# Earlier issue of the Scalar engine's share of the one-hot marks: id broadcast on the Tensor engine and distance/mark pair on the Scalar engine moved to the first half of each find step

A Trainium2 kernel in raw Bass, reviewed for correctness before it was run.

## The reference

~~~python
import numpy as np
import jax
import jax.numpy as jnp
def _softmax(x, axis=-1):
    return jax.nn.softmax(x, axis=axis)
def _gelu(x):
    return jax.nn.gelu(x, approximate=True)
def _silu(x):
    return jax.nn.silu(x)
def _sigmoid(x):
    return jax.nn.sigmoid(x)
def _layernorm(x, axis=-1, eps=1e-05):
    m = jnp.mean(x, axis=axis, keepdims=True)
    v = jnp.var(x, axis=axis, keepdims=True)
    return (x - m) / jnp.sqrt(v + eps)
def _scatter_add(tgt, idx, src, axis=0):
    return tgt.at[idx].add(src)
def _segment_sum(src, seg, n):
    return jax.ops.segment_sum(src, seg, n)
kernel_name = 'mk_dlrm_tower_d1_rec_r8_637d7f'
def setup_inputs(seed: int=0):
    np.random.seed(seed)
    _w = jnp.asarray
    def _rec_inputs():
        import jax
        import jax.numpy as jnp
        _tk = jax.random.key(seed)
        dense_ctx = jax.random.normal(jax.random.fold_in(_tk, 190), (512, 16), jnp.float32)
        ids = jnp.stack([jax.random.randint(jax.random.fold_in(_tk, 200 + f), (512,), 0, v, jnp.int32) for f, v in enumerate([1250, 1000, 1000, 1250, 12500, 12500, 1250, 125000, 1000, 12500, 1250, 1250, 1000, 1250, 12500, 1000, 12500, 1000, 1000, 1250, 1250, 12500, 1000, 1000, 1250, 1000, 12500])], axis=1)
        tbl_0 = 0.05 * jax.random.normal(jax.random.fold_in(_tk, 500 + 0), (1250, 128), jnp.float32)
        tbl_1 = 0.05 * jax.random.normal(jax.random.fold_in(_tk, 500 + 1), (1000, 128), jnp.float32)
        tbl_2 = 0.05 * jax.random.normal(jax.random.fold_in(_tk, 500 + 2), (1000, 128), jnp.float32)
        tbl_3 = 0.05 * jax.random.normal(jax.random.fold_in(_tk, 500 + 3), (1250, 128), jnp.float32)
        tbl_4 = 0.05 * jax.random.normal(jax.random.fold_in(_tk, 500 + 4), (12500, 128), jnp.float32)
        tbl_5 = 0.05 * jax.random.normal(jax.random.fold_in(_tk, 500 + 5), (12500, 128), jnp.float32)
        tbl_6 = 0.05 * jax.random.normal(jax.random.fold_in(_tk, 500 + 6), (1250, 128), jnp.float32)
        tbl_7 = 0.05 * jax.random.normal(jax.random.fold_in(_tk, 500 + 7), (125000, 128), jnp.float32)
        tbl_8 = 0.05 * jax.random.normal(jax.random.fold_in(_tk, 500 + 8), (1000, 128), jnp.float32)
        tbl_9 = 0.05 * jax.random.normal(jax.random.fold_in(_tk, 500 + 9), (12500, 128), jnp.float32)
        tbl_10 = 0.05 * jax.random.normal(jax.random.fold_in(_tk, 500 + 10), (1250, 128), jnp.float32)
        tbl_11 = 0.05 * jax.random.normal(jax.random.fold_in(_tk, 500 + 11), (1250, 128), jnp.float32)
        tbl_12 = 0.05 * jax.random.normal(jax.random.fold_in(_tk, 500 + 12), (1000, 128), jnp.float32)
        tbl_13 = 0.05 * jax.random.normal(jax.random.fold_in(_tk, 500 + 13), (1250, 128), jnp.float32)
        tbl_14 = 0.05 * jax.random.normal(jax.random.fold_in(_tk, 500 + 14), (12500, 128), jnp.float32)
        tbl_15 = 0.05 * jax.random.normal(jax.random.fold_in(_tk, 500 + 15), (1000, 128), jnp.float32)
        tbl_16 = 0.05 * jax.random.normal(jax.random.fold_in(_tk, 500 + 16), (12500, 128), jnp.float32)
        tbl_17 = 0.05 * jax.random.normal(jax.random.fold_in(_tk, 500 + 17), (1000, 128), jnp.float32)
        tbl_18 = 0.05 * jax.random.normal(jax.random.fold_in(_tk, 500 + 18), (1000, 128), jnp.float32)
        tbl_19 = 0.05 * jax.random.normal(jax.random.fold_in(_tk, 500 + 19), (1250, 128), jnp.float32)
        tbl_20 = 0.05 * jax.random.normal(jax.random.fold_in(_tk, 500 + 20), (1250, 128), jnp.float32)
        tbl_21 = 0.05 * jax.random.normal(jax.random.fold_in(_tk, 500 + 21), (12500, 128), jnp.float32)
        tbl_22 = 0.05 * jax.random.normal(jax.random.fold_in(_tk, 500 + 22), (1000, 128), jnp.float32)
        tbl_23 = 0.05 * jax.random.normal(jax.random.fold_in(_tk, 500 + 23), (1000, 128), jnp.float32)
        tbl_24 = 0.05 * jax.random.normal(jax.random.fold_in(_tk, 500 + 24), (1250, 128), jnp.float32)
        tbl_25 = 0.05 * jax.random.normal(jax.random.fold_in(_tk, 500 + 25), (1000, 128), jnp.float32)
        tbl_26 = 0.05 * jax.random.normal(jax.random.fold_in(_tk, 500 + 26), (12500, 128), jnp.float32)
        _rk = jax.random.fold_in(_tk, 7)
        W_top1 = 0.0521996 * jax.random.normal(jax.random.fold_in(_tk, 801), (367, 512), jnp.float32)
        W_top2 = 0.0441942 * jax.random.normal(jax.random.fold_in(_tk, 802), (512, 256), jnp.float32)
        W_top3 = 0.0625 * jax.random.normal(jax.random.fold_in(_tk, 803), (256, 1), jnp.float32)
        b_top1 = jnp.zeros((512,), jnp.float32)
        b_top2 = jnp.zeros((256,), jnp.float32)
        return (dense_ctx, ids, tbl_0, tbl_1, tbl_2, tbl_3, tbl_4, tbl_5, tbl_6, tbl_7, tbl_8, tbl_9, tbl_10, tbl_11, tbl_12, tbl_13, tbl_14, tbl_15, tbl_16, tbl_17, tbl_18, tbl_19, tbl_20, tbl_21, tbl_22, tbl_23, tbl_24, tbl_25, tbl_26, W_top1, b_top1, W_top2, b_top2, W_top3)
    dense_ctx, ids, tbl_0, tbl_1, tbl_2, tbl_3, tbl_4, tbl_5, tbl_6, tbl_7, tbl_8, tbl_9, tbl_10, tbl_11, tbl_12, tbl_13, tbl_14, tbl_15, tbl_16, tbl_17, tbl_18, tbl_19, tbl_20, tbl_21, tbl_22, tbl_23, tbl_24, tbl_25, tbl_26, W_top1, b_top1, W_top2, b_top2, W_top3 = _rec_inputs()
    def _L0_rec_setup():
        import jax, jax.numpy as jnp
        import numpy as np
        key = jax.random.key(seed)
        B, F, D = (2048, 27, 128)
        inputs = jax.random.normal(key, (B, F, D), dtype=jnp.float32)
        return {'inputs': inputs, 'num_feas': F}
    _L0_rec_all = _L0_rec_setup()
    _L0_rec_in = {k: v for k, v in _L0_rec_all.items() if k in ()}
    del _L0_rec_all
    return {'dense_ctx': dense_ctx, 'ids': ids, 'tbl_0': tbl_0, 'tbl_1': tbl_1, 'tbl_2': tbl_2, 'tbl_3': tbl_3, 'tbl_4': tbl_4, 'tbl_5': tbl_5, 'tbl_6': tbl_6, 'tbl_7': tbl_7, 'tbl_8': tbl_8, 'tbl_9': tbl_9, 'tbl_10': tbl_10, 'tbl_11': tbl_11, 'tbl_12': tbl_12, 'tbl_13': tbl_13, 'tbl_14': tbl_14, 'tbl_15': tbl_15, 'tbl_16': tbl_16, 'tbl_17': tbl_17, 'tbl_18': tbl_18, 'tbl_19': tbl_19, 'tbl_20': tbl_20, 'tbl_21': tbl_21, 'tbl_22': tbl_22, 'tbl_23': tbl_23, 'tbl_24': tbl_24, 'tbl_25': tbl_25, 'tbl_26': tbl_26, 'W_top1': W_top1, 'b_top1': b_top1, 'W_top2': W_top2, 'b_top2': b_top2, 'W_top3': W_top3}
def reference(dense_ctx, ids, tbl_0, tbl_1, tbl_2, tbl_3, tbl_4, tbl_5, tbl_6, tbl_7, tbl_8, tbl_9, tbl_10, tbl_11, tbl_12, tbl_13, tbl_14, tbl_15, tbl_16, tbl_17, tbl_18, tbl_19, tbl_20, tbl_21, tbl_22, tbl_23, tbl_24, tbl_25, tbl_26, W_top1, b_top1, W_top2, b_top2, W_top3):
    import jax
    import jax.numpy as jnp
    def _L0_rec_ref(inputs, num_feas):
        import jax, jax.numpy as jnp
        import numpy as np
        dot_products = jnp.einsum('bnd,bmd->bnm', inputs, inputs)
        r, c = np.tril_indices(num_feas, k=-1)
        flat_interactions = dot_products[:, c, r]
        return flat_interactions
    e = jnp.stack([tbl_0[ids[:, 0]], tbl_1[ids[:, 1]], tbl_2[ids[:, 2]], tbl_3[ids[:, 3]], tbl_4[ids[:, 4]], tbl_5[ids[:, 5]], tbl_6[ids[:, 6]], tbl_7[ids[:, 7]], tbl_8[ids[:, 8]], tbl_9[ids[:, 9]], tbl_10[ids[:, 10]], tbl_11[ids[:, 11]], tbl_12[ids[:, 12]], tbl_13[ids[:, 13]], tbl_14[ids[:, 14]], tbl_15[ids[:, 15]], tbl_16[ids[:, 16]], tbl_17[ids[:, 17]], tbl_18[ids[:, 18]], tbl_19[ids[:, 19]], tbl_20[ids[:, 20]], tbl_21[ids[:, 21]], tbl_22[ids[:, 22]], tbl_23[ids[:, 23]], tbl_24[ids[:, 24]], tbl_25[ids[:, 25]], tbl_26[ids[:, 26]]], axis=1)
    z = _L0_rec_ref(e, 27)
    z = z.reshape(z.shape[0], -1)
    h = jnp.concatenate([z, dense_ctx], axis=1)
    h = jnp.maximum(h @ W_top1 + b_top1, 0.0)
    h = jnp.maximum(h @ W_top2 + b_top2, 0.0)
    y = h @ W_top3
    return y
_drawn_inputs = setup_inputs
def setup_inputs(seed=0):
    import zlib
    import numpy as np
    out = dict(_drawn_inputs(seed))
    spreads = {'b_top1': (0.0, 0.1), 'b_top2': (0.0, 0.1)}
    factors = {}
    for name, (base, spread) in spreads.items():
        noise = np.random.default_rng([zlib.crc32(name.encode()), seed]).standard_normal(out[name].shape)
        drawn = base * np.exp(spread * noise) if base else spread * noise
        out[name] = jnp.asarray(drawn.astype(out[name].dtype))
    for name, factor in factors.items():
        out[name] = (out[name] * factor).astype(out[name].dtype)
    return out
~~~

## The kernel before

This version passed the check below.

~~~python
from contextlib import ExitStack
import concourse.bass as bass
from concourse import mybir
F32 = mybir.dt.float32
F32R = mybir.dt.float32r
I32 = mybir.dt.int32
ALU = mybir.AluOpType
ACT = mybir.ActivationFunctionType
B, F, D = 512, 27, 128
DENSE, H1, H2 = 16, 512, 256
P = 128
STRIP = 32
BANK = 512
M1, M2 = H1 // P, H2 // P
TILES = [(b, P) for b in range(0, B, P)]
TP = 125
TP_EVEN = TP // 16 * 16
FOUND = [(1, 0, 8), (2, 0, 8), (8, 0, 8), (12, 0, 8), (15, 0, 8), (17, 0, 8),
         (18, 128, 8), (22, 128, 8), (23, 128, 8), (25, 128, 8), (0, 128, 10), (3, 128, 10)]
JOBS = [(s0, B - s0) for _, s0, _ in FOUND]
CHUNKS = [c for _, _, c in FOUND]
MOST = max(CHUNKS)
NEEDED = [len([1 for s0, _ in JOBS if s0 <= b0]) for b0, _ in TILES]
MARK_SIZE = 1024
def chunks(n):
    return 1 << (MARK_SIZE // n).bit_length() - 1
UNITS = [(j, c, c + chunks(n)) for j, (_, n) in enumerate(JOBS) for c in range(0, CHUNKS[j], chunks(n))]
def units_of(j):
    return [u for u in UNITS if u[0] == j]
HALF = [units_of(j)[(len(units_of(j)) + 1) // 2][1] for j in range(len(JOBS))]
def chunks_in(j, h):
    return (0, HALF[j]) if h == 0 else (HALF[j], CHUNKS[j])
def units_in(j, h):
    return [u for u in units_of(j) if (u[1] >= HALF[j]) == bool(h)]
HELPED = 12
BY_ACT = [u for u in UNITS if u[0] < HELPED and u[2] == CHUNKS[u[0]]]
BY_DVE = [u for u in UNITS if u not in BY_ACT]
MB = 8
MARK_BUFS, RAW_BUFS, SPLIT_BUFS, ROW_BUFS = MB, 3, 3, 2
def through(units, j):
    return len([u for u in units if u[0] <= j])
def highs(j, h):
    return h + 1 if j == 0 else j + 2
PLACES = [f for f in range(F) if f not in [x for x, _, _ in FOUND]] + [f for f, _, _ in FOUND[::-1]]
def place_of(j):
    return F - 1 - j
N_GATHERED = [F - n for n in NEEDED]
SLOTS = max(N_GATHERED)
AT_ID = [sum(N_GATHERED[:i]) for i in range(len(TILES))]
PER_BANK = BANK // P
F_PITCH = -(-F // PER_BANK) * PER_BANK
GROUPS = [[range(g, min(g + PER_BANK, ng)) for g in range(0, ng, PER_BANK)] for ng in N_GATHERED]
RING_BANKS = 3
K_STEPS = (F - 1) // 2
PAIRS = F * K_STEPS
BLOCKS = -(-(PAIRS + DENSE) // P)
PAIRS_IN = [min(P, PAIRS - c * P) for c in range(BLOCKS)]
K_IN = [min(P, PAIRS + DENSE - c * P) for c in range(BLOCKS)]
DENSE_AT = PAIRS_IN[-1]
PART_BLOCKS = [[0], list(range(1, BLOCKS))]
EARLY = P // K_STEPS + 1
MIDDLE = EARLY + (F - EARLY) // 2
WARM_FIRST = 8
WARM_SECOND = 6
GRAM_PARTS = 4
def steps():
    turns = [[("turn", i, g) for g in range(len(GROUPS[i]))] for i in range(len(TILES))]
    halves = [("find", j, h) for j in range(NEEDED[0], len(JOBS)) for h in range(2)]
    def gram(i, between):
        out = []
        for q in range(GRAM_PARTS):
            out += [("gram", i, q)] + between[q]
        return out
    def l1(i):
        return [("l1", i, m) for m in range(M1)]
    def l2(i):
        return [("l2", i, m) for m in range(M2)]
    order = []
    for j in range(NEEDED[0]):
        order += [("find", j, 0), ("find", j, 1)] + turns[0][j:j + 1]
    order += turns[0][NEEDED[0]:]
    h, t = halves, turns[1]
    order += gram(0, [h[0:1], h[1:2], h[2:3], h[3:4]])
    order += t[0:1] + h[4:6] + [("pairs", 0, 0), ("pairs", 0, 1)] + t[1:2] + l1(0) + h[6:8] + t[2:3] + h[8:10] + t[3:4]
    order += h[10:]
    t = turns[2]
    order += gram(1, [[("l2", 0, 0)], [("l2", 0, 1)], [], t[0:1]])
    order += [("l3", 0)] + t[1:2] + [("pairs", 1, 0), ("pairs", 1, 1)] + l1(1) + t[2:3] + l2(1) + t[3:] + [("l3", 1)]
    t = turns[3]
    order += gram(2, [[], t[0:1], [], t[1:2]])
    order += [("pairs", 2, 0), ("pairs", 2, 1)] + l1(2) + t[2:3] + l2(2) + [("l3", 2)] + t[3:]
    order += gram(3, [[], [], [], []])
    order += [("pairs", 3, 0), ("pairs", 3, 1)] + l1(3) + l2(3) + [("l3", 3)]
    return order
STEPS = steps()
RING = [s for s in STEPS if s[0] != "gram" and s[:1] + s[2:] != ("find", 1)]
FIRST_RING = len([s for s in STEPS[:STEPS.index(("gram", 0, 0))] if s in RING])
MOVED = [s for s in RING if s[0] in ("find", "turn")]
TURNS = [s for s in STEPS if s[0] == "turn"]
LAST_OF = [max(e for e, s in enumerate(MOVED)
               if (s[1] == i if s[0] == "turn" else JOBS[s[1]][0] <= TILES[i][0])) for i in range(len(TILES))]
def marks_order():
    made, used, before = 0, 0, []
    for s in STEPS:
        n = min(len(UNITS), used + MARK_BUFS)
        before.append(UNITS[made:n])
        made = max(made, n)
        if s[0] == "find":
            used += len(units_in(s[1], s[2]))
    return before
def build(nc, ids, found_ids, tables, w1, w2, small, denseT, out):
    ctx = ExitStack()
    with ctx:
        def sb(name, shape, dt=F32):
            return ctx.enter_context(nc.sbuf_tensor(name, shape, dt))
        def pb(name, shape):
            return ctx.enter_context(nc.psum_tensor(name, shape, F32))
        def sem(name):
            return ctx.enter_context(nc.semaphore(name))
        ids_sb = sb("ids_sb", [P, sum(N_GATHERED)], I32)
        rows = sb("rows", [P, ROW_BUFS, SLOTS, D])
        rowsT = sb("rowsT", [P, B, F_PITCH])
        rowsT_f = rowsT[:, :, :].rearrange("p b f -> p f b")
        raw = sb("raw", [TP, RAW_BUFS, MOST * D])
        high = sb("high", [TP, SPLIT_BUFS, MOST * D], F32R)
        low = sb("low", [TP, SPLIT_BUFS, MOST * D], F32R)
        fids = sb("fids", [len(FOUND), B], I32)
        fids_r = sb("fids_r", [P, B], F32R)
        pick = sb("pick", [P, len(FOUND), P], F32R)
        row_no_i = {c: sb(f"row_no_i{c}", [P, c], I32) for c in sorted(set(CHUNKS))}
        row_no = {c: sb(f"row_no{c}", [P, c]) for c in sorted(set(CHUNKS))}
        away = sb("away", [TP, MARK_SIZE])
        marks = sb("marks", [TP, MARK_BUFS, MARK_SIZE], F32R)
        gram = sb("gram", [P, F + K_STEPS, STRIP])
        pairs = sb("pairs", [P, F, K_STEPS])
        pairs_flat = pairs[:, :, :].rearrange("p a k -> p (a k)")
        zT = sb("zT", [P, BLOCKS, B])
        w1_sb = sb("w1_sb", [P, BLOCKS, H1])
        w2_sb = sb("w2_sb", [P, M1, H2])
        small_sb = sb("small_sb", [P, M1 + M2 + M2])
        b1_sb, b2_sb, w3_sb = small_sb[:, 0:M1], small_sb[:, M1:M1 + M2], small_sb[:, M1 + M2:]
        h1T = sb("h1T", [P, M1, P])
        h2T = sb("h2T", [P, M2, P])
        y_sb = sb("y_sb", [1, B])
        ident = sb("ident", [P, P])
        ring = pb("ring", [P, RING_BANKS, BANK])
        ids_ps = pb("ids_ps", [P, 2, BANK])
        ids_too = pb("ids_too", [P, BANK])
        gram_ps = pb("gram_ps", [P, STRIP, STRIP])
        ids_in = sem("ids_in")
        fids_in = sem("fids_in")
        first_half_in = [sem(f"first_half_in{h}") for h in range(2)]
        raw_in = [sem(f"raw_in{r}") for r in range(RAW_BUFS)]
        w1_in = sem("w1_in")
        w2_in = sem("w2_in")
        small_in = sem("small_in")
        dense_in = sem("dense_in")
        ident_zero = sem("ident_zero")
        ident_ready = sem("ident_ready")
        row_no_made = sem("row_no_made")
        row_no_ready = sem("row_no_ready")
        gram_cleared = sem("gram_cleared")
        pick_ready = sem("pick_ready")
        fids_cleared = sem("fids_cleared")
        fids_ready = sem("fids_ready")
        row_in = [[sem(f"row_in{r}_{s}") for s in range(SLOTS)] for r in range(ROW_BUFS)]
        high_ready = sem("high_ready")
        low_ready = sem("low_ready")
        spread = sem("spread")
        spread_too = sem("spread_too")
        marked = sem("marked")
        marked_too = sem("marked_too")
        away_ready = sem("away_ready")
        marks_used = sem("marks_used")
        turned = sem("turned")
        taken = sem("taken")
        products = sem("products")
        regrouped = sem("regrouped")
        repeated = sem("repeated")
        early_ready = sem("early_ready")
        middle_ready = sem("middle_ready")
        late_ready = sem("late_ready")
        paired = sem("paired")
        z_ready = sem("z_ready")
        l1_done = sem("l1_done")
        h1_ready = sem("h1_ready")
        l2_done = sem("l2_done")
        h2_ready = sem("h2_ready")
        l3_done = sem("l3_done")
        y_ready = sem("y_ready")
        out_done = sem("out_done")
        def ring_bank(step):
            if step[0] == "find":
                step = step[:2] + (0,)
            e = RING.index(step)
            if e >= FIRST_RING:
                return ring[:, e % RING_BANKS, :]
            at = e % (RING_BANKS + 2)
            if at < RING_BANKS:
                return ring[:, at, :]
            at = (at - RING_BANKS) * STRIP // 2
            return gram_ps[:, at:at + STRIP // 2, :].rearrange("p g j -> p (g j)")
        def mark_of(unit, c):
            n = JOBS[unit[0]][1]
            return marks[:, UNITS.index(unit) % MARK_BUFS, (c - unit[1]) * n:(c - unit[1] + 1) * n]
        def marks_of(unit):
            j, c0, c1 = unit
            return marks[:, UNITS.index(unit) % MARK_BUFS, 0:(c1 - c0) * JOBS[j][1]].rearrange(
                "p (c b) -> p c b", c=c1 - c0)
        def window(n, a0, a1):
            flat = gram[0:n, :, :].rearrange("p j i -> p (j i)")
            start = flat[:, (a0 + 1) * STRIP + a0:]
            return bass.AP(start.tensor, start.offset,
                           [list(start.ap[0]), [STRIP + 1, a1 - a0], [STRIP, K_STEPS]])
        block = ctx.enter_context(nc.Block())
        @block.sync
        def _(sp):
            sp.dma_start(ids_sb[:, :], ids).then_inc(ids_in, 16)
            sp.dma_start(fids[:, :], found_ids).then_inc(fids_in, 16)
            for k, (f, _, c) in enumerate(FOUND):
                if k >= RAW_BUFS:
                    sp.wait_ge(low_ready, 2 * (k - RAW_BUFS + 1))
                whole = tables[f].rearrange("(p r) d -> p (r d)", r=c)
                if k == 0:
                    for h in range(2):
                        d0, d1 = (x * D for x in chunks_in(k, h))
                        for p0, p1 in ((0, TP_EVEN), (TP_EVEN, TP)):
                            sp.dma_start(raw[p0:p1, k, d0:d1], whole[p0:p1, d0:d1]).then_inc(first_half_in[h], 16)
                else:
                    for p0, p1 in ((0, TP_EVEN), (TP_EVEN, TP)):
                        sp.dma_start(raw[p0:p1, k % RAW_BUFS, 0:c * D],
                                     whole[p0:p1, :]).then_inc(raw_in[k % RAW_BUFS], 16)
                if k == 1:
                    sp.dma_start(small_sb[:, :], small).then_inc(small_in, 16)
                if k == 4:
                    sp.dma_start(zT[DENSE_AT:DENSE_AT + DENSE, BLOCKS - 1, :], denseT).then_inc(dense_in, 16)
                if 4 <= k < 4 + BLOCKS:
                    c = k - 4
                    whole_16 = K_IN[c] // 16 * 16
                    for p0, p1 in ((0, whole_16), (whole_16, K_IN[c])):
                        if p1 > p0:
                            sp.dma_start(w1_sb[p0:p1, c, :], w1[c * P + p0:c * P + p1, :]).then_inc(w1_in, 16)
                if k == 4 + BLOCKS:
                    sp.dma_start(w2_sb[:, :, :], w2.rearrange("(m p) n -> p m n", p=P)).then_inc(w2_in, 16)
            sp.wait_ge(y_ready, len(TILES))
            sp.dma_start(out, y_sb[:, :]).then_inc(out_done, 16)
            sp.wait_ge(out_done, 16)
        @block.gpsimd
        def _(pool):
            nc.gpsimd.memset(ident[:, :], 0.0).then_inc(ident_zero, 1)
            pool.wait_ge(ident_zero, 1)
            nc.gpsimd.affine_select(out=ident[:, :], in_=ident[:, :], compare_op=ALU.not_equal, fill=1.0,
                                    base=0, pattern=[[-1, P]], channel_multiplier=1).then_inc(ident_ready, 1)
            for c in row_no_i:
                nc.gpsimd.iota(row_no_i[c][:, :], pattern=[[1, c]], base=0,
                               channel_multiplier=c).then_inc(row_no_made, 1)
            for i, (_, n) in enumerate(TILES):
                if i == 0:
                    pool.wait_ge(ids_in, 16)
                for s in range(N_GATHERED[i]):
                    if i >= ROW_BUFS and s % PER_BANK == 0:
                        pool.wait_ge(turned, TURNS.index(("turn", i - ROW_BUFS, s // PER_BANK)) + 1)
                    nc.gpsimd.indirect_dma_start(
                        out=rows[0:n, i % ROW_BUFS, s, :], out_offset=None, in_=tables[PLACES[s]],
                        in_offset=bass.IndirectOffsetOnAxis(ap=ids_sb[0:n, AT_ID[i] + s:AT_ID[i] + s + 1], axis=0),
                    ).then_inc(row_in[i % ROW_BUFS][s], 16)
        @block.tensor
        def _(pe):
            def use_ring(step):
                at = RING.index(step)
                held = [s for s in RING[:at] if ring_bank(s) == ring_bank(step)]
                if held:
                    kind, i, *part = held[-1]
                    if kind == "pairs":
                        pe.wait_ge(z_ready, 2 * i + part[0] + 1)
                    elif kind == "l1":
                        pe.wait_ge(h1_ready, M1 * i + part[0] + 1)
                    elif kind == "l2":
                        pe.wait_ge(h2_ready, M2 * i + part[0] + 1)
                    elif kind == "l3":
                        pe.wait_ge(y_ready, i + 1)
                    else:
                        pe.wait_ge(taken, MOVED.index(held[-1]) + 1)
                return ring_bank(step)
            def spread_ids(j):
                b0, n = JOBS[j]
                if j >= 2:
                    pe.wait_ge(marked, through(BY_DVE, j - 2))
                nc.tensor.matmul(ids_ps[:, j % 2, 0:n], pick[:, j, :], fids_r[:, b0:b0 + n],
                                 start=True, stop=True).then_inc(spread, 1)
            def spread_ids_too(j):
                b0, n = JOBS[j]
                if j >= 1:
                    pe.wait_ge(away_ready, j)
                nc.tensor.matmul(ids_too[:, 0:n], pick[:, j, :], fids_r[:, b0:b0 + n],
                                 start=True, stop=True).then_inc(spread_too, 1)
            def warm(times, bank):
                for _ in range(times):
                    nc.tensor.matmul(bank[:, 0:P], ident[:, :], ident[:, :], start=True, stop=True)
            pe.wait_ge(ident_ready, 1)
            warm(WARM_FIRST, ring[:, 0, :])
            pe.wait_ge(fids_ready, 1)
            pe.wait_ge(pick_ready, 1)
            spread_ids(0)
            spread_ids_too(0)
            spread_ids(1)
            warm(WARM_SECOND, ring[:, 0, :])
            pe.wait_ge(gram_cleared, 1)
            for step in STEPS:
                kind, i = step[:2]
                if kind == "find":
                    _, n = JOBS[i]
                    half = step[2]
                    bank = use_ring(step) if half == 0 else ring_bank(step)
                    pe.wait_ge(low_ready, 2 * i + half + 1)
                    for unit in units_in(i, half):
                        _, c0, c1 = unit
                        if c1 == CHUNKS[i] and i + 2 < len(JOBS):
                            spread_ids(i + 2)
                        if c1 == CHUNKS[i] and i + 1 < HELPED:
                            spread_ids_too(i + 1)
                        if unit in BY_ACT:
                            pe.wait_ge(marked_too, BY_ACT.index(unit) + 1)
                        else:
                            pe.wait_ge(marked, BY_DVE.index(unit) + 1)
                        for c in range(c0, c1):
                            for part in (high, low):
                                last = nc.tensor.matmul(
                                    bank[:, 0:n], part[:, i % SPLIT_BUFS, c * D:(c + 1) * D], mark_of(unit, c),
                                    start=c == 0 and part is high, stop=c == CHUNKS[i] - 1 and part is low)
                        last.then_inc(marks_used, 1)
                elif kind == "turn":
                    n = TILES[i][1]
                    bank = use_ring(step)
                    for m, s in enumerate(GROUPS[i][step[2]]):
                        pe.wait_ge(row_in[i % ROW_BUFS][s], 16 * (i // ROW_BUFS + 1))
                        last = nc.tensor.transpose(bank[:, m * n:(m + 1) * n],
                                                   rows[0:n, i % ROW_BUFS, s, :], ident[0:n, 0:n])
                    last.then_inc(turned, 1)
                elif kind == "gram":
                    b0, n = TILES[i]
                    part = step[2]
                    if part == 0:
                        pe.wait_ge(taken, LAST_OF[i] + 1)
                        if i >= 1:
                            pe.wait_ge(regrouped, 2 * i)
                    for g in range(part * STRIP // GRAM_PARTS, (part + 1) * STRIP // GRAM_PARTS):
                        for s in range(n // STRIP):
                            places = rowsT[:, b0 + s * STRIP + g, 0:F]
                            last = nc.tensor.matmul(gram_ps[s * STRIP:s * STRIP + F, g, 0:F], places, places,
                                                    start=True, stop=True)
                    if part == GRAM_PARTS - 1:
                        last.then_inc(products, 1)
                elif kind == "pairs":
                    n = TILES[i][1]
                    bank = use_ring(step)
                    if step[2] == 0:
                        pe.wait_ge(early_ready, i + 1)
                    else:
                        pe.wait_ge(middle_ready, i + 1)
                        pe.wait_ge(late_ready, i + 1)
                    for c in PART_BLOCKS[step[2]]:
                        last = nc.tensor.transpose(bank[0:PAIRS_IN[c], c * P:c * P + n],
                                                   pairs_flat[0:n, c * P:c * P + PAIRS_IN[c]],
                                                   ident[0:n, 0:n])
                    last.then_inc(paired, 1)
                elif kind == "l1":
                    b0, n = TILES[i]
                    m = step[2]
                    if i == 0 and m == 0:
                        pe.wait_ge(w1_in, 16 * (BLOCKS + 1))
                        pe.wait_ge(dense_in, 16)
                    bank = use_ring(step)
                    for c in range(BLOCKS):
                        if m == 0 and c < 2:
                            pe.wait_ge(z_ready, 2 * i + c + 1)
                        last = nc.tensor.matmul(bank[:, 0:n],
                                                w1_sb[0:K_IN[c], c, m * P:(m + 1) * P],
                                                zT[0:K_IN[c], c, b0:b0 + n],
                                                start=c == 0, stop=c == BLOCKS - 1)
                    last.then_inc(l1_done, 1)
                elif kind == "l2":
                    n = TILES[i][1]
                    m = step[2]
                    if i == 0 and m == 0:
                        pe.wait_ge(w2_in, 16)
                    bank = use_ring(step)
                    for c in range(M1):
                        if m == 0:
                            pe.wait_ge(h1_ready, M1 * i + c + 1)
                        last = nc.tensor.matmul(bank[:, 0:n],
                                                w2_sb[:, c, m * P:(m + 1) * P], h1T[:, c, 0:n],
                                                start=c == 0, stop=c == M1 - 1)
                    last.then_inc(l2_done, 1)
                elif kind == "l3":
                    n = TILES[i][1]
                    bank = use_ring(step)
                    for c in range(M2):
                        pe.wait_ge(h2_ready, M2 * i + c + 1)
                        last = nc.tensor.matmul(bank[0:1, 0:n], w3_sb[:, c:c + 1], h2T[:, c, 0:n],
                                                start=c == 0, stop=c == M2 - 1)
                    last.then_inc(l3_done, 1)
        @block.vector
        def _(dve):
            nc.vector.memset(gram_ps[:, :, :], 0.0).then_inc(gram_cleared, 1)
            nc.vector.memset(fids_r[:, :].bitcast(F32), 0.0).then_inc(fids_cleared, 1)
            dve.wait_ge(ident_ready, 1)
            nc.vector.tensor_copy(pick[:, :, :], ident[:, 0:len(FOUND)].rearrange("p (k o) -> p k o", o=1)
                                  .to_broadcast([P, len(FOUND), P])).then_inc(pick_ready, 1)
            dve.wait_ge(row_no_made, len(row_no))
            for c in row_no:
                nc.vector.tensor_copy(row_no[c][:, :], row_no_i[c][:, :]).then_inc(row_no_ready, 1)
            dve.wait_ge(fids_cleared, 1)
            dve.wait_ge(fids_in, 16)
            nc.vector.tensor_copy(fids_r[0:len(FOUND), :], fids[:, :]).then_inc(fids_ready, 1)
            dve.wait_ge(row_no_ready, len(row_no))
            def subtract(j, h):
                dve.wait_ge(high_ready, highs(j, h))
                d0, d1 = (x * D for x in chunks_in(j, h))
                nc.vector.tensor_tensor(low[:, j % SPLIT_BUFS, d0:d1], raw[:, j % RAW_BUFS, d0:d1],
                                        high[:, j % SPLIT_BUFS, d0:d1].bitcast(F32),
                                        ALU.subtract).then_inc(low_ready, 1)
            def mark(unit):
                j, c0, c1 = unit
                n = JOBS[j][1]
                u = UNITS.index(unit)
                if c0 == 0:
                    dve.wait_ge(spread, j + 1)
                if u >= MARK_BUFS:
                    dve.wait_ge(marks_used, u - MARK_BUFS + 1)
                which = row_no[CHUNKS[j]][0:TP, c0:c1].rearrange("p (c o) -> p c o", o=1)
                index = ids_ps[0:TP, j % 2, 0:n].rearrange("p (o b) -> p o b", o=1)
                nc.vector.tensor_tensor(marks_of(unit), index.to_broadcast([TP, c1 - c0, n]),
                                        which.to_broadcast([TP, c1 - c0, n]), ALU.is_equal).then_inc(marked, 1)
                if c0 in (0, HALF[j]):
                    subtract(j, int(c0 != 0))
            for step, units in zip(STEPS, marks_order()):
                kind, i, *more = step
                for unit in units:
                    if unit in BY_DVE:
                        mark(unit)
                if kind == "gram" and more[0] == GRAM_PARTS - 1:
                    n = TILES[i][1]
                    dve.wait_ge(products, i + 1)
                    if i >= 1:
                        dve.wait_ge(late_ready, i)
                        dve.wait_ge(paired, 2 * i)
                    for j0, j1 in ((0, K_STEPS), (K_STEPS, F)):
                        nc.vector.transpose(gram[0:n, j0:j1, :], gram_ps[0:n, :, j0:j1].rearrange("p s j -> p j s"),
                                            ).then_inc(regrouped, 1)
                    dve.wait_ge(regrouped, 2 * i + 2)
                    nc.vector.tensor_copy(pairs[0:n, 0:EARLY, :], window(n, 0, EARLY)).then_inc(early_ready, 1)
                    dve.wait_ge(repeated, i + 1)
                    nc.vector.tensor_copy(pairs[0:n, EARLY:MIDDLE, :],
                                          window(n, EARLY, MIDDLE)).then_inc(middle_ready, 1)
                elif kind == "pairs":
                    b0, n = TILES[i]
                    dve.wait_ge(paired, 2 * i + more[0] + 1)
                    for c in PART_BLOCKS[more[0]]:
                        last = nc.vector.tensor_copy(zT[0:PAIRS_IN[c], c, b0:b0 + n],
                                                     ring_bank(step)[0:PAIRS_IN[c], c * P:c * P + n])
                    last.then_inc(z_ready, 1)
        @block.scalar
        def _(act):
            def split(k):
                if k >= RAW_BUFS:
                    act.wait_ge(raw_in[k % RAW_BUFS], 32 * (k // RAW_BUFS + (k % RAW_BUFS > 0)))
                else:
                    act.wait_ge(raw_in[k], 32)
                if k >= SPLIT_BUFS:
                    act.wait_ge(marks_used, through(UNITS, k - SPLIT_BUFS))
                nc.scalar.copy(high[:, k % SPLIT_BUFS, 0:CHUNKS[k] * D],
                               raw[:, k % RAW_BUFS, 0:CHUNKS[k] * D]).then_inc(high_ready, 1)
            def distances(unit):
                j, c0, c1 = unit
                n = JOBS[j][1]
                if j == 0:
                    act.wait_ge(row_no_ready, len(row_no))
                act.wait_ge(spread_too, j + 1)
                if j >= 1:
                    act.wait_ge(marked_too, j)
                for c in range(c0, c1):
                    last = nc.scalar.activation(away[:, (c - c0) * n:(c - c0 + 1) * n], ids_too[0:TP, 0:n],
                                                ACT.Abs, bias=row_no[CHUNKS[j]][0:TP, c:c + 1], scale=-1.0)
                last.then_inc(away_ready, 1)
            def mark(unit):
                j, c0, c1 = unit
                n = JOBS[j][1]
                u = UNITS.index(unit)
                act.wait_ge(away_ready, j + 1)
                if u >= MARK_BUFS:
                    act.wait_ge(marks_used, u - MARK_BUFS + 1)
                nc.scalar.activation(marks[:, u % MARK_BUFS, 0:(c1 - c0) * n], away[:, 0:(c1 - c0) * n], ACT.Relu,
                                     bias=1.0, scale=-1.0).then_inc(marked_too, 1)
            for h in range(2):
                act.wait_ge(first_half_in[h], 32)
                d0, d1 = (x * D for x in chunks_in(0, h))
                nc.scalar.copy(high[:, 0, d0:d1], raw[:, 0, d0:d1]).then_inc(high_ready, 1)
            turns = 0
            for step, units in zip(STEPS, marks_order()):
                kind, i = step[:2]
                for unit in units:
                    if unit[1] == 0 and unit[0] + 1 < SPLIT_BUFS:
                        split(unit[0] + 1)
                    if unit == BY_ACT[0]:
                        distances(unit)
                        mark(unit)
                if kind == "find" and step[2] == 1:
                    b0, n = JOBS[i]
                    if i + 1 < HELPED:
                        distances(BY_ACT[i + 1])
                        mark(BY_ACT[i + 1])
                    act.wait_ge(marks_used, through(UNITS, i))
                    nc.scalar.copy(rowsT_f[:, place_of(i), b0:b0 + n],
                                   ring_bank(step)[:, 0:n]).then_inc(taken, 1)
                    if i + SPLIT_BUFS < len(JOBS):
                        split(i + SPLIT_BUFS)
                elif kind == "turn":
                    b0, n = TILES[i]
                    group = GROUPS[i][step[2]]
                    turns += 1
                    act.wait_ge(turned, turns)
                    src = ring_bank(step)[:, 0:len(group) * n]
                    nc.scalar.copy(rowsT[:, b0:b0 + n, group[0]:group[-1] + 1],
                                   src.rearrange("p (f b) -> p b f", b=n)).then_inc(taken, 1)
                elif kind == "gram" and step[2] == GRAM_PARTS - 1:
                    n = TILES[i][1]
                    act.wait_ge(regrouped, 2 * i + 1)
                    nc.scalar.copy(gram[0:n, F:F + K_STEPS, K_STEPS:F],
                                   gram[0:n, 0:K_STEPS, K_STEPS:F]).then_inc(repeated, 1)
                    act.wait_ge(repeated, i + 1)
                    act.wait_ge(regrouped, 2 * i + 2)
                    nc.scalar.copy(pairs[0:n, MIDDLE:F, :], window(n, MIDDLE, F)).then_inc(late_ready, 1)
                elif kind == "l1":
                    n = TILES[i][1]
                    m = step[2]
                    if i == 0 and m == 0:
                        act.wait_ge(small_in, 16)
                    act.wait_ge(l1_done, M1 * i + m + 1)
                    nc.scalar.activation(h1T[:, m, 0:n], ring_bank(step)[:, 0:n], ACT.Relu,
                                         bias=b1_sb[:, m:m + 1]).then_inc(h1_ready, 1)
                elif kind == "l2":
                    n = TILES[i][1]
                    m = step[2]
                    act.wait_ge(l2_done, M2 * i + m + 1)
                    nc.scalar.activation(h2T[:, m, 0:n], ring_bank(step)[:, 0:n], ACT.Relu,
                                         bias=b2_sb[:, m:m + 1]).then_inc(h2_ready, 1)
                elif kind == "l3":
                    b0, n = TILES[i]
                    act.wait_ge(l3_done, i + 1)
                    nc.scalar.copy(y_sb[0:1, b0:b0 + n], ring_bank(step)[0:1, 0:n]).then_inc(y_ready, 1)
def kernel(**inputs):
    import concourse.bacc as bacc
    import numpy as np
    from concourse.bass_utils import run_bass_kernel_spmd
    order = []
    for a in range(F):
        for k in range(1, K_STEPS + 1):
            low, high = sorted((PLACES[a], PLACES[(a + k) % F]))
            order.append(high * (high - 1) // 2 + low)
    order += range(PAIRS, PAIRS + DENSE)
    ids = np.asarray(inputs["ids"])
    w1 = np.asarray(inputs["W_top1"])
    b1, b2, w3 = (np.asarray(inputs[n]) for n in ("b_top1", "b_top2", "W_top3"))
    arrays = {
        "ids": np.concatenate([ids[b0:b0 + n, PLACES[:ng]] for (b0, n), ng in zip(TILES, N_GATHERED)], axis=1),
        "found_ids": np.ascontiguousarray(ids[:, [f for f, _, _ in FOUND]].T),
        **{f"tbl_{f}": np.asarray(inputs[f"tbl_{f}"]) for f in range(F)},
        "w1": np.ascontiguousarray(w1[order]),
        "w2": np.asarray(inputs["W_top2"]),
        "small": np.concatenate([x.reshape(-1, P).T for x in (b1, b2, w3)], axis=1),
        "denseT": np.ascontiguousarray(np.asarray(inputs["dense_ctx"]).T),
    }
    nc = bacc.Bacc("TRN2", target_bir_lowering=False, num_devices=1)
    at = {n: nc.dram_tensor(n, a.shape, mybir.dt.from_np(a.dtype), kind="ExternalInput").ap()
          for n, a in arrays.items()}
    out = nc.dram_tensor("y", (1, B), F32, kind="ExternalOutput").ap()
    build(nc, at["ids"], at["found_ids"], [at[f"tbl_{f}"] for f in range(F)],
          at["w1"], at["w2"], at["small"], at["denseT"], out)
    result = run_bass_kernel_spmd(nc, [arrays], core_ids=[0])
    return result.results[0]["y"].reshape(B, 1)
~~~

## The change

The Scalar engine builds the last mark unit of every job: it takes |row − id| from a broadcast of the ids in `ids_too`, then Relu(1 − |.|). The change moves this work half a job earlier. The Tensor engine broadcasts job i+1's ids before the first unit of job i, and the Scalar engine computes distances and marks for job i+1 at `("find", i, 0)` instead of `("find", i, 1)`. The marks should then be ready well before the Tensor engine needs them, and the Scalar engine can turn to evacuating the found rows as soon as the second half ends.

~~~diff
--- before.py
+++ after.py
@@ -316,9 +316,9 @@
                     for unit in units_in(i, half):
                         _, c0, c1 = unit
                         if c1 == CHUNKS[i] and i + 2 < len(JOBS):
                             spread_ids(i + 2)
-                        if c1 == CHUNKS[i] and i + 1 < HELPED:
+                        if c0 == 0 and i + 1 < HELPED:
                             spread_ids_too(i + 1)
                         if unit in BY_ACT:
                             pe.wait_ge(marked_too, BY_ACT.index(unit) + 1)
                         else:
@@ -504,13 +504,13 @@
                         split(unit[0] + 1)
                     if unit == BY_ACT[0]:
                         distances(unit)
                         mark(unit)
-                if kind == "find" and step[2] == 1:
+                if kind == "find" and step[2] == 0 and i + 1 < HELPED:
+                    distances(BY_ACT[i + 1])
+                    mark(BY_ACT[i + 1])
+                elif kind == "find" and step[2] == 1:
                     b0, n = JOBS[i]
-                    if i + 1 < HELPED:
-                        distances(BY_ACT[i + 1])
-                        mark(BY_ACT[i + 1])
                     act.wait_ge(marks_used, through(UNITS, i))
                     nc.scalar.copy(rowsT_f[:, place_of(i), b0:b0 + n],
                                    ring_bank(step)[:, 0:n]).then_inc(taken, 1)
                     if i + SPLIT_BUFS < len(JOBS):
~~~

## The check

The check is the build for the chip, then a run in the instruction-level simulator with its race detector on. The run must end, and the outputs must be finite and agree with the reference within bounds. The ways it can end:

A. it passes
B. a data race: two accesses to the same memory (SBUF, PSUM or DRAM) that nothing orders, a PSUM bank conflict among them
C. a semaphore race: a wait that different increments can meet, or an increment or clear that is not ordered with a wait and can change what the wait sees
D. deadlock or hang: instructions wait on each other for ever, whether the build finds the cycle, the simulator stops, or the run times out
E. NaN or inf turns up in an output or on the way
F. wrong values: finite, but they differ from the reference by more than the check allows
G. a read of memory that was never written or still holds another tile's data, or an access out of bounds
H. the build refuses the kernel: no space, an operand or instruction that the hardware rules do not allow, or a check of the builder such as low-precision accumulation
I. the chip stops the program with an error

## The review, before the run

Geometry. `chunks(n)` is 2 for both n=512 and n=384. Jobs 0–9 therefore have 4 units and jobs 10 and 11 have 5, 50 in all. `HALF` is 4, or 6 for the long jobs. `BY_ACT` holds units 3, 7, …, 39, 44, 49.

**Deadlock (main risk).** The Scalar engine now blocks at `("find", i, 0)`, so each of its waits must be met by work that does not need a later Scalar step.
- `act.wait_ge(spread_too, j + 1)` with j=i+1 needs `spread_ids_too(i+1)`, which the Tensor engine issues before the first unit of find(i,0).
- Ahead of that, the Tensor engine passes `use_ring` and `low_ready >= 2i+1`. A held bank belongs to an earlier step, which the Scalar or Vector engine has already reached in order.
- `subtract(i,0)` needs `split(i)`, which is done at find(i-3,1) or in the prologue.
- `spread_ids_too(i+1)` waits `away_ready >= i+1`, that is `distances` of job i. The Scalar engine now does this at find(i-1,0), and for i=0 in the `BY_ACT[0]` branch before the first step. No cycle.
- `mark(BY_ACT[i+1])` has u=4i+7 for i≤8 and waits `marks_used >= 4i`, all units through job i-1. Job i-1's own Scalar mark was made at find(i-2,0), so the Tensor engine can finish it.
- For i=9, u=44 and the wait is 37: unit 36, the first unit of find(9,0), must be consumed. The Vector engine makes unit 36, and the broadcast precedes it.
- For i=10, u=49 and the wait is 42: units 40 and 41, both Vector units in the first half of job 10. Job 10's Scalar unit 44 lies in the second half and was marked at find(9,0).

These last two are the places that deserve the least trust, because the Scalar engine waits there on progress inside the same half step. Both close.

**Vector side.** Unit 36 is queued at gram(0,3) and waits `spread >= 10`, from `spread_ids(9)` in find(7,1). On the way there the Tensor engine passes the gram(0,3) step itself without a Vector wait, since `regrouped` is only waited on for i≥1. `spread_ids` keeps its old place. The Scalar engine at find(7,0) now does job 8's marks before its gram(0,3) work. Those need only the start of find(7,0) and 28 used units.

**`ids_too` (one PSUM bank).** The Tensor engine writes and the Scalar engine reads. Write j waits `away_ready >= j`; read j waits `spread_too >= j+1`. Writes total 1+11=12 and reads 12. `c0 == 0` holds once per job, so no broadcast is duplicated or lost. The allocation is 3+2+1+2=8 banks, so `ids_too` shares its bank with nothing. The Trainium skill's page "PSUM — Partial Sum Buffer" limits the clearing effect of a starting matmul to its own bank, so a broadcast beside the ring bank's accumulation is harmless.

**`away`.** Overwritten after `marked_too >= j`, read after `away_ready >= j+1`. Both guards are unchanged.

**`marks` slots.** Slot u%8 is rewritten only after unit u-8 is counted in `marks_used`, and units are consumed in `UNITS` order. The Tensor engine still waits `marked_too` by index before reading. Units 3 and 7 are first uses.

**`high`, `raw`, `rowsT`, ring banks.** `split`, the evacuation copy and `taken` stay at `step[2] == 1` with their own waits. Nothing relied on the old place of `distances` for ordering.

**Semaphores.** `spread_too` rises only on the Tensor engine, and `away_ready` and `marked_too` only on the Scalar engine. No wait can be met by a different producer.

**Control flow.** find(11,0) fails both the `if` and the `elif`, and correctly does nothing. `step[2]` is guarded by `kind == "find"`, so the two-element `("l3", i)` is safe. The prologue still runs `split(1)`, job 0's mark and `split(2)` before step 0.

**Numerics, shapes, dtypes.** Operands, biases and functions are identical; only issue order changes. The accumulation order in the find bank is unchanged, and no new unwritten read appears.

Chances: A 0.94, B 0.015, C 0.005, D 0.025, E 0.002, F 0.005, G 0.003, H 0.003, I 0.002.

Forecast: A

## The result

The version passed the check.

## An earlier try

An earlier version of this change deadlocked:

~~~text
DeadlockException: Deadlock detected!
simulate(): machine quiescent with 30 timeline(s) still parked — deadlock:
  core 0 I-1656: parked on SemWait { wait: SyncWait { sync_type: semaphore, id: 163, ant_name: Some("spread"), wait_mode: sem_ge_imm, wait_value: Some(12), wait_reg: None }, receive_overhead_ns: 11 }
  core 0 I-1855: parked on SemWait { wait: SyncWait { sync_type: semaphore, id: 168, ant_name: Some("marks_used"), wait_mode: sem_ge_imm, wait_value: Some(37), wait_reg: None }, receive_overhead_ns: 8 }
  core 0 I-1857: parked on DeviceAcquire { device: Engine { engine: Activation, component: WAIT_STAGE }, role: OTHER, parts: DeviceParts { mask: 65535, mode: 0 } }
  core 0 I-294: parked on SemWait { wait: SyncWait { sync_type: semaphore, id: 169, ant_name: Some("turned"), wait_mode: sem_ge_imm, wait_value: Some(9), wait_reg: None }, receive_overhead_ns: 8 }
  core 0 I-794: parked on DeviceAcquire { device: Engine { engine: PE, component: WAIT_STAGE }, role: OTHER, parts: DeviceParts { mask: 65535, mode: 0 } }
[cut]
~~~

From that version to this one:

~~~diff
--- before.py
+++ after.py
@@ -305,7 +305,6 @@
             spread_ids_too(0)
             spread_ids(1)
             warm(WARM_SECOND, ring[:, 0, :])
-            spread_ids_too(1)
             pe.wait_ge(gram_cleared, 1)
             for step in STEPS:
                 kind, i = step[:2]
@@ -318,8 +317,8 @@
                         _, c0, c1 = unit
                         if c1 == CHUNKS[i] and i + 2 < len(JOBS):
                             spread_ids(i + 2)
-                        if c1 == CHUNKS[i] and i + 2 < HELPED:
-                            spread_ids_too(i + 2)
+                        if c0 == 0 and i + 1 < HELPED:
+                            spread_ids_too(i + 1)
                         if unit in BY_ACT:
                             pe.wait_ge(marked_too, BY_ACT.index(unit) + 1)
                         else:
@@ -503,18 +502,17 @@
                 for unit in units:
                     if unit[1] == 0 and unit[0] + 1 < SPLIT_BUFS:
                         split(unit[0] + 1)
-                    if unit in BY_ACT[:2]:
+                    if unit == BY_ACT[0]:
                         distances(unit)
                         mark(unit)
-                if kind == "find" and step[2] == 1:
+                if kind == "find" and step[2] == 0 and i + 1 < HELPED:
+                    distances(BY_ACT[i + 1])
+                    mark(BY_ACT[i + 1])
+                elif kind == "find" and step[2] == 1:
                     b0, n = JOBS[i]
-                    if i + 2 < HELPED:
-                        distances(BY_ACT[i + 2])
                     act.wait_ge(marks_used, through(UNITS, i))
                     nc.scalar.copy(rowsT_f[:, place_of(i), b0:b0 + n],
                                    ring_bank(step)[:, 0:n]).then_inc(taken, 1)
-                    if i + 2 < HELPED:
-                        mark(BY_ACT[i + 2])
                     if i + SPLIT_BUFS < len(JOBS):
                         split(i + SPLIT_BUFS)
                 elif kind == "turn":
~~~

## Which parts matter

Each of these was run through the same check:

- the change without its part at lines 320 to 320 (from `if c1 == CHUNKS[i] and i + 1 < HELPED:`) of the kernel before: passed the check
- the change without its part at lines 508 to 512 (from `if kind == "find" and step[2] == 1:`) of the kernel before: passed the check

## Why

**What the change moves.** The Scalar engine now makes job i+1's `distances` and `mark` at `("find", i, 0)`. The Tensor engine broadcasts the ids for it before job i's first unit. The values are the same, and only the order of issue in two queues changes, so the main question is whether any wait now depends on work queued behind it.

**The riskiest wait.** `mark` holds `act.wait_ge(marks_used, u - MARK_BUFS + 1)`. Jobs 0 to 9 have four units and jobs 10 and 11 have five, so `BY_ACT` holds units 3, 7, …, 39, 44, 49.
- For i ≤ 8 the unit is 4i+7 and the wait is 4i (unit 7, at i = 0, has none). That is every unit through job i−1, all consumed before `find(i,0)`.
- At `find(9,0)` the unit is 44 and the wait is 37, so unit 36 must be consumed. That is the first unit of `find(9,0)` itself.
- At `find(10,0)` the unit is 49 and the wait is 42, so units 40 and 41 must be consumed. They are the first two of that half step.

In both late cases the Tensor engine needs from the Scalar engine only work from earlier steps. Find step 9 takes ring entry 23, bank 2, last held by `("l1", 0, 1)`. The Scalar engine drains that before it reaches `find(9,0)`. The Vector engine makes units 36, 40 and 41.

**What broke the earlier try.** It looked two jobs ahead and called `mark(BY_ACT[i + 2])` at `find(i,1)`. For i ≤ 7 the wait was 4i+4, which `through(UNITS, i)` already meets. For i = 8 the unit is 44, the wait is 37, and only 36 units belong to jobs 0 to 8.

The tool shows a wait on `marks_used` with `wait_value: Some(37)`. No other such wait has this value: `u - MARK_BUFS + 1` is 37 only for unit 44, which the Scalar engine marks, and `through` gives multiples of 4 up to 40, then 45 and 50.

In code order, the waiter is that mark, on the Scalar engine at `find(8,1)`. After it in `STEPS` come `pairs(0,0)`, `pairs(0,1)`, `turn(1,1)`, the four `l1(0)` steps, and then `find(9,0)`, where the Tensor engine would consume unit 36.

On the way, `l1(0,2)` is ring entry 21, bank 0, last held by `turn(1,1)`, entry 18. It waits for the Scalar engine's copy of that turn, which sits behind the parked mark. So the Scalar engine waits for the Tensor engine's unit 36, and the Tensor engine waits for the Scalar engine's `taken`.

The Vector engine's wait on `spread` for 12 fits. It is for job 11's first unit, whose broadcast comes in `find(9,1)`.

**The broadcast bank and `away`.** `pe.wait_ge(away_ready, j)` keeps `ids_too` from being rewritten before it is read. `act.wait_ge(marked_too, j)` does the same for `away`. Both guards are unchanged. `c0 == 0` is true once per job, so twelve broadcasts meet twelve reads.

**Parts left out.** Both runs with one part left out passed.
- With the broadcast left late, the Scalar engine's wait at `find(i,0)` is met only in the second half, and in between the Tensor engine needs nothing that is queued behind that wait.
- With the Scalar part left late, the early broadcast waits on `distances` from `find(i-1,1)`, which comes earlier in the queue.

So the two moves do not depend on each other for correctness.

**Not settled.** The tool text is cut before naming the Tensor engine's own wait, so `l1(0,2)` is derived from the code. The earlier try's early `distances` and early `mark` were not run apart. No run shown gives a time, so any gain is not shown.

## On a chip

The order rests on semaphore waits in the code, not on simulated timing, so nothing shown suggests that other engine speeds would close a cycle. The Trainium skill's page "PSUM — Partial Sum Buffer" says that the chip raises an error when two engines touch one bank and quadrant together; the code guards `ids_too` against that with `spread_too` and `away_ready`. No chip run is shown.

## The review in hindsight

The forecast was right. The deciding step was to put numbers on the two late marks: "For i=9, u=44 and the wait is 37: unit 36, the first unit of find(9,0), must be consumed", and the same for unit 49. It named those as the places to trust least, and 37 is the very wait on which the earlier try parked.

One step was thinner than its conclusion. "A held bank belongs to an earlier step, which the Scalar or Vector engine has already reached in order" holds only if no Scalar or Vector wait queued ahead of that bank's drain needs Tensor work queued behind the `use_ring`. The earlier try had a Scalar wait that did. The review supplied that half by checking each mark's wait, but it did not work out the ring banks on the path to `find(9,0)`: entry 23, bank 2, last held by `("l1", 0, 1)`. Doing so would have shown that the Tensor engine gets there on work the Scalar engine has already queued.

## What to carry to other kernels

When work moves earlier in an in-order engine queue, compute each of its waits with real numbers for every trip, above all where the sizes change: the earlier try's waits were met for the four-unit jobs and fell one short at the first five-unit job. For a wait that is not yet met at its new place, list every step between it and the work that meets it. Check whether any of them needs something queued behind the wait, such as a bank that the same engine must drain.
